# Finer-grained waits at the start of the second and third FFN layers, and an output store split into two halves

A Trainium2 kernel in raw Bass, reviewed for correctness before it was run.

## The reference

~~~python
import numpy as np
import jax
import jax.numpy as jnp
def _softmax(x, axis=-1):
    return jax.nn.softmax(x, axis=axis)
def _gelu(x):
    return jax.nn.gelu(x, approximate=True)
def _silu(x):
    return jax.nn.silu(x)
def _sigmoid(x):
    return jax.nn.sigmoid(x)
def _layernorm(x, axis=-1, eps=1e-05):
    m = jnp.mean(x, axis=axis, keepdims=True)
    v = jnp.var(x, axis=axis, keepdims=True)
    return (x - m) / jnp.sqrt(v + eps)
def _scatter_add(tgt, idx, src, axis=0):
    return tgt.at[idx].add(src)
def _segment_sum(src, seg, n):
    return jax.ops.segment_sum(src, seg, n)
kernel_name = 'mk_seq_preln_d1_jaxref_r4_5b5533'
def setup_inputs(seed: int=0):
    np.random.seed(seed)
    _w = jnp.asarray
    def _L0_attn_setup():
        import jax, jax.numpy as jnp
        import numpy as np
        H = 16
        def _pairwise_l2(pos):
            sq = jnp.sum((pos[:, :, None, :] - pos[:, None, :, :]) ** 2, axis=-1)
            safe = jnp.where(sq > 0, sq, 1.0)
            return jnp.where(sq > 0, jnp.sqrt(safe), 0.0)
        key = jax.random.key(seed)
        ks = jax.random.split(key, 12)
        B, S, D = (2, 512, 256)
        init = lambda k, shape: jax.random.normal(k, shape, dtype=jnp.float32) * 0.02
        return {'x': jax.random.normal(ks[0], (B, S, D), dtype=jnp.float32), 'wq': init(ks[1], (D, D)), 'bq': init(ks[2], (D,)), 'wk': init(ks[3], (D, D)), 'bk': init(ks[4], (D,)), 'wv': init(ks[5], (D, D)), 'bv': init(ks[6], (D,)), 'wo': init(ks[7], (D, D)), 'bo': init(ks[8], (D,)), 'w3d': init(ks[9], (3, D)), 'b3d': init(ks[10], (3,))}
    _L0_attn_in = _L0_attn_setup()
    def _L0_ffn_setup():
        import jax, jax.numpy as jnp
        import numpy as np
        import math
        D_IN = 256
        FEATURES = (1024, 1024, 256)
        BATCH, SEQ = (8, 512)
        def _conn_dense(kernel_bool, x):
            w = jnp.where(kernel_bool, jnp.float32(1.0), jnp.float32(-1.0))
            return x @ w
        key = jax.random.key(seed)
        kx, kk0, kk1, kk2 = jax.random.split(key, 4)
        x = jax.random.normal(kx, (BATCH, SEQ, D_IN), dtype=jnp.float32)
        k0 = jax.random.randint(kk0, (2 * D_IN, FEATURES[0]), 0, 2).astype(jnp.bool_)
        k1 = jax.random.randint(kk1, (FEATURES[0], FEATURES[1]), 0, 2).astype(jnp.bool_)
        k2 = jax.random.randint(kk2, (FEATURES[1], FEATURES[2]), 0, 2).astype(jnp.bool_)
        s0 = jnp.asarray(1.0 / math.sqrt(2 * D_IN), dtype=jnp.float32)
        s1 = jnp.asarray(1.0 / math.sqrt(FEATURES[0]), dtype=jnp.float32)
        s2 = jnp.asarray(1.0 / math.sqrt(FEATURES[1]), dtype=jnp.float32)
        return {'x': x, 'k0': k0, 'k1': k1, 'k2': k2, 's0': s0, 's1': s1, 's2': s2}
    _L0_ffn_in = _L0_ffn_setup()
    _d = {'L0_attn_x': _L0_attn_in['x'], 'L0_attn_wq': _L0_attn_in['wq'], 'L0_attn_bq': _L0_attn_in['bq'], 'L0_attn_wk': _L0_attn_in['wk'], 'L0_attn_bk': _L0_attn_in['bk'], 'L0_attn_wv': _L0_attn_in['wv'], 'L0_attn_bv': _L0_attn_in['bv'], 'L0_attn_wo': _L0_attn_in['wo'], 'L0_attn_bo': _L0_attn_in['bo'], 'L0_attn_w3d': _L0_attn_in['w3d'], 'L0_attn_b3d': _L0_attn_in['b3d'], 'L0_ffn_k0': _L0_ffn_in['k0'], 'L0_ffn_k1': _L0_ffn_in['k1'], 'L0_ffn_k2': _L0_ffn_in['k2'], 'L0_ffn_s0': _L0_ffn_in['s0'], 'L0_ffn_s1': _L0_ffn_in['s1'], 'L0_ffn_s2': _L0_ffn_in['s2']}
    _x0 = _d['L0_attn_x']
    _d['L0_attn_x'] = jax.random.normal(jax.random.fold_in(jax.random.key(seed), 1), (8, 512, 256), dtype=_x0.dtype)
    del _x0
    return _d
def reference(L0_attn_x, L0_attn_wq, L0_attn_bq, L0_attn_wk, L0_attn_bk, L0_attn_wv, L0_attn_bv, L0_attn_wo, L0_attn_bo, L0_attn_w3d, L0_attn_b3d, L0_ffn_k0, L0_ffn_k1, L0_ffn_k2, L0_ffn_s0, L0_ffn_s1, L0_ffn_s2):
    def _L0_attn_ref(x, wq, bq, wk, bk, wv, bv, wo, bo, w3d, b3d):
        import jax, jax.numpy as jnp
        import numpy as np
        H = 16
        def _pairwise_l2(pos):
            sq = jnp.sum((pos[:, :, None, :] - pos[:, None, :, :]) ** 2, axis=-1)
            safe = jnp.where(sq > 0, sq, 1.0)
            return jnp.where(sq > 0, jnp.sqrt(safe), 0.0)
        B, S, D = x.shape
        hd = D // H
        scale = 1.0 / hd ** 0.5
        V = (x @ wv.T + bv).reshape(B, S, H, hd).transpose(0, 2, 1, 3)
        pos = x @ w3d.T + b3d
        dist = _pairwise_l2(pos)
        scores = -dist[:, None, :, :] * scale
        causal = jnp.triu(jnp.ones((S, S), dtype=bool), k=1)
        scores = jnp.where(causal[None, None], -jnp.inf, scores)
        attn = jax.nn.softmax(scores, axis=-1)
        attn = jnp.nan_to_num(attn, nan=0.0)
        out = jnp.einsum('bhqk,bhkd->bhqd', attn, V)
        out = out.transpose(0, 2, 1, 3).reshape(B, S, D)
        return out @ wo.T + bo
    def _L0_ffn_ref(x, k0, k1, k2, s0, s1, s2):
        import jax, jax.numpy as jnp
        import numpy as np
        import math
        D_IN = 256
        FEATURES = (1024, 1024, 256)
        BATCH, SEQ = (8, 512)
        def _conn_dense(kernel_bool, x):
            w = jnp.where(kernel_bool, jnp.float32(1.0), jnp.float32(-1.0))
            return x @ w
        h = jnp.concatenate([x, -x], axis=-1)
        h = s0 * _conn_dense(k0, h)
        h = jax.nn.relu(h) * 2
        h = s1 * _conn_dense(k1, h)
        h = jax.nn.relu(h) * 2
        h = s2 * _conn_dense(k2, h)
        return h
    x = L0_attn_x
    x = x + _L0_attn_ref(_layernorm(x, axis=-1), L0_attn_wq, L0_attn_bq, L0_attn_wk, L0_attn_bk, L0_attn_wv, L0_attn_bv, L0_attn_wo, L0_attn_bo, L0_attn_w3d, L0_attn_b3d)
    x = x + _L0_ffn_ref(_layernorm(x, axis=-1), L0_ffn_k0, L0_ffn_k1, L0_ffn_k2, L0_ffn_s0, L0_ffn_s1, L0_ffn_s2)
    return x
_drawn_inputs = setup_inputs
def setup_inputs(seed=0):
    import zlib
    import numpy as np
    out = dict(_drawn_inputs(seed))
    spreads = {}
    factors = {'L0_attn_wv': 4.824,
     'L0_attn_bv': 8.0,
     'L0_attn_wo': 4.188,
     'L0_attn_bo': 3.003,
     'L0_attn_w3d': 8.0,
     'L0_attn_b3d': 8.0}
    for name, (base, spread) in spreads.items():
        noise = np.random.default_rng([zlib.crc32(name.encode()), seed]).standard_normal(out[name].shape)
        drawn = base * np.exp(spread * noise) if base else spread * noise
        out[name] = jnp.asarray(drawn.astype(out[name].dtype))
    for name, factor in factors.items():
        out[name] = (out[name] * factor).astype(out[name].dtype)
    return out
~~~

## The kernel before

This version passed the check below.

~~~python
from contextlib import ExitStack
import concourse.bass as bass
from concourse import mybir
ALU = mybir.AluOpType
ACT = mybir.ActivationFunctionType
F32 = mybir.dt.float32
F16 = mybir.dt.float16
BF16 = mybir.dt.bfloat16
U8 = mybir.dt.uint8
P = 128
HEADS = 16
EPS = 1e-5
TINY = 2.0 ** -100
XN_SCALE = 2.0 ** 10
W0_SCALE = 2.0 ** -4
W1_SCALE = 2.0 ** -10
OUT_SCALE = 2.0 ** 4 * 4.0
FBANKS = 3
def block_kernel(nc, x, wv, bv, wo, bo, w3d, b3d, k0, k1, k2, s0, s1, s2, out):
    BATCHES, SEQ, D = x.shape
    FF = k1.shape[0]
    NT = SEQ // P
    ND = D // P
    NF = FF // P
    COORDS = w3d.shape[0]
    PARTS = 3
    SCORE_SCALE = 1.0 / (D // HEADS) ** 0.5
    USES = 2 * NF + NT // 2
    VC = D + COORDS
    ROW = [sum(SEQ - j * P for j in range(kt)) for kt in range(NT)]
    NS = ROW[-1] + SEQ - (NT - 1) * P
    CHUNKS = [(0, SEQ), (SEQ, NS)]
    assert USES % FBANKS == 0 and FF == k0.shape[1] and k0.shape[0] == 2 * D
    with ExitStack() as ctx:
        def sb(name, shape, dt):
            return ctx.enter_context(nc.sbuf_tensor(name, shape, dt))
        def psum(name, shape, dt=F32):
            return ctx.enter_context(nc.psum_tensor(name, shape, dt))
        def sem(name):
            return ctx.enter_context(nc.semaphore(name))
        ident = sb("ident", [P, P], F32)
        ident16 = sb("ident16", [P, P], F16)
        identb = sb("identb", [P, P], BF16)
        causal = sb("causal", [P, P], F32)
        pick = sb("pick", [PARTS * COORDS, COORDS, P], BF16)
        neg_half = sb("neg_half", [P, NT], F32)
        wo_rows = sb("wo_rows", [P, ND, D], F32)
        wv_rows = sb("wv_rows", [P, ND, D], F32)
        small_rows = sb("small_rows", [ND * (COORDS + 1), P], F32)
        small_cols = sb("small_cols", [P, ND * (COORDS + 1)], F32)
        bv_wide = sb("bv_wide", [P, ND, P], F32)
        wo_t = sb("wo_t", [P, ND, D], F32)
        wvo = sb("wvo", [P, ND, VC], F32)
        bo_wide = sb("bo_wide", [P, D], F32)
        v_bias = sb("v_bias", [P, D], F32)
        b3d_wide = sb("b3d_wide", [P, COORDS], F32)
        scales = sb("scales", [P, 3], F32)
        signs = sb("signs", [P, 2], F32)
        magnitudes = sb("magnitudes", [P, 2], F32)
        w_factors = sb("w_factors", [P, 3], F32)
        out_factor = sb("out_factor", [P, 2], F32)
        k0_bits = sb("k0_bits", [P, 2 * ND, FF], U8)
        k1_bits = sb("k1_bits", [P, NF, FF], U8)
        k2_bits = sb("k2_bits", [P, NF, D], U8)
        w0_diff = sb("w0_diff", [P, ND, FF], F16)
        w0 = sb("w0", [P, ND, FF], F16)
        w1 = sb("w1", [P, NF, FF], F16)
        w2 = sb("w2", [P, NF, D], F16)
        x_in = sb("x_in", [P, NT, D], F32)
        x_keep = sb("x_keep", [P, NT, D], F32)
        stats1 = sb("stats1", [P, NT, 6], F32)
        mean1 = sb("mean1", [P, NT], F32)
        part1 = sb("part1", [P, 4, NT], F32)
        ve1 = sb("ve1", [P, NT], F32)
        rstd1 = sb("rstd1", [P, NT], F32)
        xn1 = sb("xn1", [P, NT, D], F32)
        xn1_t = sb("xn1_t", [P, ND, SEQ], F32)
        v = sb("v", [P, NT, D + 1], F32)
        pos = sb("pos", [P, NT, COORDS], F32)
        pos_neg = sb("pos_neg", [P, NT, COORDS], F32)
        pos_rest = sb("pos_rest", [P, 2, NT, COORDS], F32)
        pos_parts = sb("pos_parts", [P, NT, PARTS, COORDS], BF16)
        pos_t = sb("pos_t", [PARTS * COORDS, SEQ], BF16)
        square = sb("square", [P, COORDS, NS], F32)
        sum_xy = sb("sum_xy", [P, NS], F32)
        sum_xyz = sb("sum_xyz", [P, NS], F32)
        dist = sb("dist", [P, NS], F32)
        probs = sb("probs", [P, NS], F32)
        rsum = sb("rsum", [P, NT], F32)
        x1_new = sb("x1_new", [P, NT, D], F32)
        x1_cur = sb("x1_cur", [P, NT, D], F32)
        stats2 = sb("stats2", [P, NT, 6], F32)
        mean2 = sb("mean2", [P, NT], F32)
        part2 = sb("part2", [P, 4, NT], F32)
        ve2 = sb("ve2", [P, NT], F32)
        rstd2 = sb("rstd2", [P, NT], F32)
        xn2 = sb("xn2", [P, NT, D], F32)
        xn2_hi = sb("xn2_hi", [P, NT, D], F16)
        xn2_lo = sb("xn2_lo", [P, NT, D], F16)
        h_t = sb("h_t", [P, 2, ND, SEQ], F16)
        r0 = sb("r0", [P, 2, NF, SEQ], F16)
        r1 = sb("r1", [P, 2, NF, SEQ], F16)
        y = sb("y", [P, NT, D], F32)
        fbank = [psum(f"fbank{i}", [P, 512]) for i in range(FBANKS)]
        coord_bank = [psum(f"coord_bank{c}", [P, SEQ]) for c in range(COORDS)]
        mbank = [psum(f"mbank{i}", [P, 512]) for i in range(2)]
        small_loaded = sem("small_loaded")
        wo_loaded = sem("wo_loaded")
        wv_loaded = sem("wv_loaded")
        rows_loaded = sem("rows_loaded")
        scales_loaded = sem("scales_loaded")
        k0_loaded = sem("k0_loaded")
        k1_loaded = sem("k1_loaded")
        k2_loaded = sem("k2_loaded")
        filled = sem("filled")
        ident_made = sem("ident_made")
        consts_made = sem("consts_made")
        ones_made = sem("ones_made")
        wo_turned = sem("wo_turned")
        wo_t_made = sem("wo_t_made")
        small_turned = sem("small_turned")
        small_made = sem("small_made")
        bv_spread = sem("bv_spread")
        wvo_summed = sem("wvo_summed")
        wvo_made = sem("wvo_made")
        signs_made = sem("signs_made")
        factors_made = sem("factors_made")
        out_factor_made = sem("out_factor_made")
        w0_diffed = sem("w0_diffed")
        w0_made = sem("w0_made")
        w1_made = sem("w1_made")
        w2_made = sem("w2_made")
        x_loaded = sem("x_loaded")
        keep_loaded = sem("keep_loaded")
        stats1_done = sem("stats1_done")
        part1_done = sem("part1_done")
        ve1_done = sem("ve1_done")
        rstd1_done = sem("rstd1_done")
        xn1_done = sem("xn1_done")
        xn1_turned = sem("xn1_turned")
        xn1_t_even = sem("xn1_t_even")
        xn1_t_odd = sem("xn1_t_odd")
        v_summed = sem("v_summed")
        v_done = sem("v_done")
        pos_done = sem("pos_done")
        pos_neg_done = sem("pos_neg_done")
        split_done = sem("split_done")
        pos_turned = sem("pos_turned")
        pos_t_done = sem("pos_t_done")
        coords_spread = sem("coords_spread")
        squares_done = sem("squares_done")
        sum_xy_done = sem("sum_xy_done")
        sum_xyz_done = sem("sum_xyz_done")
        dist_done = sem("dist_done")
        exp_done = sem("exp_done")
        masked = sem("masked")
        attn_summed = sem("attn_summed")
        rsum_done = sem("rsum_done")
        x1_done = sem("x1_done")
        x1_moved = sem("x1_moved")
        stats2_done = sem("stats2_done")
        part2_done = sem("part2_done")
        ve2_done = sem("ve2_done")
        rstd2_done = sem("rstd2_done")
        xn2_done = sem("xn2_done")
        hi_done = sem("hi_done")
        lo_done = sem("lo_done")
        xn2_turned = sem("xn2_turned")
        h_hi_done = sem("h_hi_done")
        h_lo_done = sem("h_lo_done")
        bank_summed = sem("bank_summed")
        relu_hi_done = sem("relu_hi_done")
        bank_free = sem("bank_free")
        y_stored = sem("y_stored")
        block = ctx.enter_context(nc.Block())
        def tokens(dram, i):
            return dram[i].rearrange("(t p) d -> p t d", p=P)
        def spread(vector):
            return vector.rearrange("(a n) -> a n", a=1).to_broadcast([P, vector.shape[0]])
        @block.sync
        def _(sp):
            def load_x(i):
                if not (isinstance(i, int) and i == 0):
                    sp.wait_ge(xn1_done, i * NT)
                sp.dma_start(x_in[:, :, :], tokens(x, i)).then_inc(x_loaded, 16)
            def load_keep(i):
                if not (isinstance(i, int) and i == 0):
                    sp.wait_ge(x1_done, i * NT)
                sp.dma_start(x_keep[:, :, :], tokens(x, i)).then_inc(keep_loaded, 16)
            def move_x1(i):
                sp.dma_start(x1_cur[:, :, :], x1_new[:, :, :]).then_inc(x1_moved, 16)
            def store_y(n):
                sp.wait_ge(bank_free, n * USES + USES + FBANKS)
                sp.dma_start(tokens(out, n), y[:, :, :]).then_inc(y_stored, 16)
            load_x(0)
            sp.dma_start(wo_rows[:, :, :], wo.rearrange("(c p) d -> p c d", p=P)).then_inc(wo_loaded, 16)
            sp.dma_start(wv_rows[:, :, :], wv.rearrange("(c p) d -> p c d", p=P)).then_inc(wv_loaded, 16)
            sp.dma_start(k1_bits[:, :, :], k1.rearrange("(c p) f -> p c f", p=P)).then_inc(k1_loaded, 16)
            sp.dma_start(k0_bits[:, :, :], k0.rearrange("(c p) f -> p c f", p=P)).then_inc(k0_loaded, 16)
            sp.dma_start(k2_bits[:, :, :], k2.rearrange("(c p) f -> p c f", p=P)).then_inc(k2_loaded, 16)
            load_keep(0)
            load_x(1)
            load_keep(1)
            move_x1(0)
            load_x(2)
            def body(n, keep, ahead):
                if ahead:
                    load_x(n + 3)
                if keep:
                    load_keep(n + 2)
                store_y(n)
                sp.wait_ge(y_stored, n * 16 + 16)
                sp.wait_ge(x1_done, n * NT + 2 * NT)
                move_x1(n + 1)
            with sp.Fori(0, BATCHES - 3) as n:
                body(n, True, True)
            body(BATCHES - 3, True, False)
            body(BATCHES - 2, False, False)
            store_y(BATCHES - 1)
            sp.wait_ge(y_stored, BATCHES * 16)
        @block.gpsimd
        def _(pool):
            def rstd1_of(i):
                pool.wait_ge(ve1_done, i * 1 + 1)
                nc.gpsimd.tensor_tensor(rstd1[:, :], ve1[:, :], neg_half[:, :], ALU.pow).then_inc(rstd1_done, 1)
            def rstd2_of(i):
                pool.wait_ge(ve2_done, i * 1 + 1)
                nc.gpsimd.tensor_tensor(rstd2[:, :], ve2[:, :], neg_half[:, :], ALU.pow).then_inc(rstd2_done, 1)
            def mask(i):
                for kt in range(NT):
                    pool.wait_ge(exp_done, i * 2 + (1 if kt == 0 else 2))
                    diagonal = probs[:, ROW[kt]:ROW[kt] + P]
                    nc.gpsimd.tensor_tensor(diagonal, diagonal, causal[:, :], ALU.mult).then_inc(masked, 1)
            def low_part(i):
                for t in range(NT):
                    pool.wait_ge(hi_done, i * NT + t + 1)
                    nc.gpsimd.tensor_tensor(xn2_lo[:, t, :], xn2[:, t, :], xn2_hi[:, t, :],
                                            ALU.subtract).then_inc(lo_done, 1)
            nc.gpsimd.memset(ident[:, :], 0.0).then_inc(filled, 1)
            nc.gpsimd.memset(neg_half[:, :], -0.5).then_inc(filled, 1)
            nc.gpsimd.memset(causal[:, :], 1.0).then_inc(filled, 1)
            nc.gpsimd.memset(pick[:, :, :], 0.0).then_inc(filled, 1)
            pool.wait_ge(filled, 1)
            nc.gpsimd.affine_select(out=ident[:, :], in_=ident[:, :], compare_op=ALU.not_equal, fill=1.0, base=0,
                                    pattern=[[-1, P]], channel_multiplier=1).then_inc(ident_made, 1)
            pool.wait_ge(ident_made, 1)
            nc.gpsimd.tensor_copy(identb[:, :], ident[:, :]).then_inc(ident_made, 1)
            nc.gpsimd.tensor_copy(ident16[:, :], ident[:, :]).then_inc(ident_made, 1)
            rstd1_of(0)
            pool.wait_ge(filled, 4)
            nc.gpsimd.affine_select(out=causal[:, :], in_=causal[:, :], compare_op=ALU.is_ge, fill=0.0, base=0,
                                    pattern=[[1, P]], channel_multiplier=-1).then_inc(consts_made, 1)
            for part in range(PARTS):
                pool.wait_ge(consts_made, 1 + part)
                nc.gpsimd.affine_select(out=pick[:, :, :], in_=pick[:, :, :], compare_op=ALU.not_equal, fill=1.0,
                                        base=-COORDS * part, pattern=[[-1, COORDS], [0, P]],
                                        channel_multiplier=1).then_inc(consts_made, 1)
            pool.wait_ge(k1_loaded, 16)
            pool.wait_ge(factors_made, 3)
            for c in range(NF // 2):
                nc.gpsimd.tensor_scalar(w1[:, c, :], k1_bits[:, c, :], w_factors[:, 1:2], w_factors[:, 2:3],
                                        ALU.mult, ALU.add).then_inc(w1_made, 1)
            mask(0)
            rstd1_of(1)
            rstd2_of(0)
            low_part(0)
            pool.wait_ge(k2_loaded, 16)
            nc.gpsimd.tensor_scalar(w2[:, :, :], k2_bits[:, :, :], 2.0, -1.0, ALU.mult, ALU.add).then_inc(w2_made, 1)
            def body(n, ahead):
                if ahead:
                    rstd1_of(n + 2)
                mask(n + 1)
                rstd2_of(n + 1)
                low_part(n + 1)
            with pool.Fori(0, BATCHES - 2) as n:
                body(n, True)
            body(BATCHES - 2, False)
        @block.scalar
        def _(act):
            def turn_even(i):
                act.wait_ge(xn1_turned, i * ND + 1)
                if not (isinstance(i, int) and i == 0):
                    act.wait_ge(v_summed, i * NT)
                nc.scalar.activation(xn1_t[:, 0, :], mbank[0][:, :], ACT.Copy).then_inc(xn1_t_even, 1)
            def pos_t_out(i):
                act.wait_ge(pos_turned, i * 1 + 1)
                if not (isinstance(i, int) and i == 0):
                    act.wait_ge(coords_spread, i * 1)
                pt = mbank[0][0:PARTS * COORDS, 0:SEQ // 2].bitcast(BF16)
                nc.scalar.activation(pos_t[:, :], pt, ACT.Copy).then_inc(pos_t_done, 1)
            def squares(i, kt):
                if kt == 0:
                    act.wait_ge(coords_spread, i * 1 + 1)
                    act.wait_ge(pos_neg_done, i * 1 + 1)
                    if not (isinstance(i, int) and i == 0):
                        act.wait_ge(sum_xyz_done, i * 2)
                n = SEQ - kt * P
                for c in range(COORDS):
                    last = nc.scalar.activation(square[:, c, ROW[kt]:ROW[kt] + n], coord_bank[c][:, kt * P:SEQ],
                                                ACT.Square, bias=pos_neg[:, kt, c:c + 1])
                last.then_inc(squares_done, 1)
            def distance(i, h):
                act.wait_ge(sum_xyz_done, i * 2 + h + 1)
                a, b = CHUNKS[h]
                nc.scalar.activation(dist[:, a:b], sum_xyz[:, a:b], ACT.Sqrt).then_inc(dist_done, 1)
            def exponent(i, h):
                act.wait_ge(dist_done, i * 2 + h + 1)
                if h == 0 and not (isinstance(i, int) and i == 0):
                    act.wait_ge(attn_summed, i * NT)
                a, b = CHUNKS[h]
                nc.scalar.activation(probs[:, a:b], dist[:, a:b], ACT.Exp, scale=-SCORE_SCALE).then_inc(exp_done, 1)
            def high_part(i):
                for t in range(NT):
                    act.wait_ge(xn2_done, i * NT + t + 1)
                    if t == 0 and not (isinstance(i, int) and i == 0):
                        act.wait_ge(xn2_turned, i * 2)
                    nc.scalar.activation(xn2_hi[:, t, :], xn2[:, t, :], ACT.Copy).then_inc(hi_done, 1)
            def h_hi_out(i):
                act.wait_ge(xn2_turned, i * 2 + 1)
                nc.scalar.activation(h_t[:, 0, :, :], mbank[0][:, :].bitcast(F16), ACT.Copy).then_inc(h_hi_done, 1)
            def relu_hi(n, use):
                act.wait_ge(bank_summed, n * USES + use + 1)
                r = r0 if use < NF else r1
                nc.scalar.activation(r[:, 0, use % NF, :], fbank[use % FBANKS][:, :], ACT.Relu)\
                    .then_inc(relu_hi_done, 1)
            act.dma_start(small_rows[0:COORDS, :], w3d[:, 0:P]).then_inc(small_loaded, 16)
            act.dma_start(small_rows[COORDS:2 * COORDS, :], w3d[:, P:D]).then_inc(small_loaded, 16)
            act.dma_start(small_rows[2 * COORDS:, :], bv.rearrange("(c p) -> c p", p=P)).then_inc(small_loaded, 16)
            for j, s in enumerate((s0, s1, s2)):
                act.dma_start(scales[:, j:j + 1], spread(s)).then_inc(scales_loaded, 16)
            act.dma_start(bo_wide[:, :], spread(bo)).then_inc(rows_loaded, 16)
            act.dma_start(b3d_wide[:, :], spread(b3d)).then_inc(rows_loaded, 16)
            for c in range(ND):
                act.wait_ge(wo_turned, c + 1)
                nc.scalar.activation(wo_t[:, c, :], mbank[c][:, 0:D], ACT.Copy).then_inc(wo_t_made, 1)
            turn_even(0)
            act.wait_ge(k1_loaded, 16)
            act.wait_ge(factors_made, 3)
            for c in range(NF // 2, NF):
                nc.scalar.activation(w1[:, c, :], k1_bits[:, c, :], ACT.Identity, bias=w_factors[:, 2:3],
                                     scale=w_factors[:, 1:2]).then_inc(w1_made, 1)
            pos_t_out(0)
            for kt in range(NT):
                squares(0, kt)
            for h in range(2):
                distance(0, h)
            for h in range(2):
                exponent(0, h)
            high_part(0)
            turn_even(1)
            h_hi_out(0)
            def body(n, attention, ahead):
                relu_hi(n, 0)
                relu_hi(n, 1)
                if attention:
                    pos_t_out(n + 1)
                for m in range(2, NF):
                    relu_hi(n, m)
                if attention:
                    squares(n + 1, 0)
                relu_hi(n, NF)
                if attention:
                    squares(n + 1, 1)
                    squares(n + 1, 2)
                relu_hi(n, NF + 1)
                if attention:
                    squares(n + 1, 3)
                    distance(n + 1, 0)
                relu_hi(n, NF + 2)
                if attention:
                    distance(n + 1, 1)
                    exponent(n + 1, 0)
                relu_hi(n, NF + 3)
                if attention:
                    exponent(n + 1, 1)
                relu_hi(n, NF + 4)
                relu_hi(n, NF + 5)
                relu_hi(n, NF + 6)
                if attention:
                    high_part(n + 1)
                if ahead:
                    turn_even(n + 2)
                relu_hi(n, NF + 7)
                if attention:
                    h_hi_out(n + 1)
            with act.Fori(0, BATCHES - 2) as n:
                body(n, True, True)
            body(BATCHES - 2, True, False)
            body(BATCHES - 1, False, False)
        @block.vector
        def _(dve):
            def moments(i, stats, stats_done, mean, ve, part, part_done, scale, ve_done):
                dve.wait_ge(stats_done, i * NT + NT)
                nc.vector.tensor_tensor(part[:, 0, :], stats[:, :, 1], stats[:, :, 4], ALU.add).then_inc(part_done, 1)
                nc.vector.tensor_tensor(part[:, 1, :], stats[:, :, 1], stats[:, :, 4], ALU.subtract)\
                    .then_inc(part_done, 1)
                nc.vector.scalar_tensor_tensor(out=part[:, 2, :], in0=stats[:, :, 2], scalar=D * EPS,
                                               in1=stats[:, :, 5], op0=ALU.add, op1=ALU.add).then_inc(part_done, 1)
                dve.wait_ge(part_done, i * 5 + 2)
                nc.vector.scalar_tensor_tensor(out=part[:, 3, :], in0=part[:, 1, :], scalar=0.25 * scale,
                                               in1=part[:, 1, :], op0=ALU.mult, op1=ALU.mult).then_inc(part_done, 1)
                nc.vector.tensor_scalar(mean[:, :], part[:, 0, :], 0.5, None, ALU.mult).then_inc(part_done, 1)
                dve.wait_ge(part_done, i * 5 + 4)
                nc.vector.scalar_tensor_tensor(out=ve[:, :], in0=part[:, 2, :], scalar=scale / D,
                                               in1=part[:, 3, :], op0=ALU.mult, op1=ALU.add).then_inc(ve_done, 1)
            def ln1(i):
                dve.wait_ge(x_loaded, i * 16 + 16)
                for t in range(NT):
                    nc.vector.bn_stats(stats1[:, t, :], x_in[:, t, :]).then_inc(stats1_done, 1)
                moments(i, stats1, stats1_done, mean1, ve1, part1, part1_done, 1.0, ve1_done)
            def normalize1(i):
                dve.wait_ge(rstd1_done, i * 1 + 1)
                dve.wait_ge(part1_done, i * 5 + 5)
                if not (isinstance(i, int) and i == 0):
                    dve.wait_ge(xn1_turned, i * ND)
                for t in range(NT):
                    nc.vector.tensor_scalar(xn1[:, t, :], x_in[:, t, :], mean1[:, t:t + 1], rstd1[:, t:t + 1],
                                            ALU.subtract, ALU.mult).then_inc(xn1_done, 1)
            def turn_odd(i):
                dve.wait_ge(xn1_turned, i * ND + 2)
                if not (isinstance(i, int) and i == 0):
                    dve.wait_ge(v_summed, i * NT)
                nc.vector.tensor_copy(xn1_t[:, 1, :], mbank[1][:, :]).then_inc(xn1_t_odd, 1)
            def v_out(i, t):
                dve.wait_ge(v_summed, i * NT + t + 1)
                if t == 0 and not (isinstance(i, int) and i == 0):
                    dve.wait_ge(attn_summed, i * NT)
                    dve.wait_ge(squares_done, i * NT)
                nc.vector.tensor_tensor(pos[:, t, :], mbank[t % 2][:, D:VC], b3d_wide[:, :], ALU.add)\
                    .then_inc(pos_done, 1)
                nc.vector.tensor_tensor(v[:, t, 0:D], mbank[t % 2][:, 0:D], v_bias[:, :], ALU.add)\
                    .then_inc(v_done, 1)
            def split_pos(i):
                dve.wait_ge(pos_done, i * NT + NT)
                nc.vector.tensor_scalar(pos_neg[:, :, :], pos[:, :, :], -1.0, None, ALU.mult).then_inc(pos_neg_done, 1)
                nc.vector.tensor_copy(pos_parts[:, :, 0, :], pos[:, :, :]).then_inc(split_done, 1)
                dve.wait_ge(split_done, i * 5 + 1)
                nc.vector.tensor_tensor(pos_rest[:, 0], pos[:, :, :], pos_parts[:, :, 0, :], ALU.subtract)\
                    .then_inc(split_done, 1)
                dve.wait_ge(split_done, i * 5 + 2)
                nc.vector.tensor_copy(pos_parts[:, :, 1, :], pos_rest[:, 0]).then_inc(split_done, 1)
                dve.wait_ge(split_done, i * 5 + 3)
                nc.vector.tensor_tensor(pos_rest[:, 1], pos_rest[:, 0], pos_parts[:, :, 1, :], ALU.subtract)\
                    .then_inc(split_done, 1)
                dve.wait_ge(split_done, i * 5 + 4)
                nc.vector.tensor_copy(pos_parts[:, :, 2, :], pos_rest[:, 1]).then_inc(split_done, 1)
            def sums(i, h):
                a, b = CHUNKS[h]
                dve.wait_ge(squares_done, i * NT + (1 if h == 0 else NT))
                nc.vector.scalar_tensor_tensor(out=sum_xy[:, a:b], in0=square[:, 0, a:b], scalar=TINY,
                                               in1=square[:, 1, a:b], op0=ALU.max, op1=ALU.add)\
                    .then_inc(sum_xy_done, 1)
                dve.wait_ge(sum_xy_done, i * 2 + h + 1)
                nc.vector.tensor_tensor(sum_xyz[:, a:b], sum_xy[:, a:b], square[:, 2, a:b], ALU.add)\
                    .then_inc(sum_xyz_done, 1)
            def residual(i, t):
                dve.wait_ge(attn_summed, i * NT + t + 1)
                nc.vector.reciprocal(rsum[:, t:t + 1], mbank[t % 2][:, D:D + 1]).then_inc(rsum_done, 1)
                if t == 0:
                    dve.wait_ge(keep_loaded, i * 16 + 16)
                    if not (isinstance(i, int) and i == 0):
                        dve.wait_ge(x1_moved, i * 16)
                dve.wait_ge(rsum_done, i * NT + t + 1)
                nc.vector.scalar_tensor_tensor(out=x1_new[:, t, :], in0=mbank[t % 2][:, 0:D], scalar=rsum[:, t:t + 1],
                                               in1=x_keep[:, t, :], op0=ALU.mult, op1=ALU.add).then_inc(x1_done, 1)
            def ln2_stats(i, t):
                dve.wait_ge(x1_done, i * NT + t + 1)
                nc.vector.bn_stats(stats2[:, t, :], x1_new[:, t, :]).then_inc(stats2_done, 1)
            def ln2_var(i):
                moments(i, stats2, stats2_done, mean2, ve2, part2, part2_done, XN_SCALE ** -2, ve2_done)
            def normalize2(i):
                dve.wait_ge(rstd2_done, i * 1 + 1)
                dve.wait_ge(part2_done, i * 5 + 5)
                if not (isinstance(i, int) and i == 0):
                    dve.wait_ge(lo_done, i * NT)
                for t in range(NT):
                    nc.vector.tensor_scalar(xn2[:, t, :], x1_new[:, t, :], mean2[:, t:t + 1], rstd2[:, t:t + 1],
                                            ALU.subtract, ALU.mult).then_inc(xn2_done, 1)
            def h_lo_out(i):
                dve.wait_ge(xn2_turned, i * 2 + 2)
                nc.vector.tensor_copy(h_t[:, 1, :, :], mbank[1][:, :].bitcast(F16)).then_inc(h_lo_done, 1)
            def relu_lo(n, use):
                r = r0 if use < NF else r1
                dve.wait_ge(relu_hi_done, n * 2 * NF + use + 1)
                nc.vector.scalar_tensor_tensor(out=r[:, 1, use % NF, :], in0=fbank[use % FBANKS][:, :], scalar=0.0,
                                               in1=r[:, 0, use % NF, :], op0=ALU.max, op1=ALU.subtract)\
                    .then_inc(bank_free, 1)
            def finish(n, half):
                use = 2 * NF + half
                dve.wait_ge(bank_summed, n * USES + use + 1)
                if half == 0:
                    dve.wait_ge(x1_moved, n * 16 + 16)
                t = 2 * half
                z = fbank[use % FBANKS][:, :].rearrange("p (t d) -> p t d", d=D)
                nc.vector.scalar_tensor_tensor(out=y[:, t:t + 2, :], in0=z, scalar=out_factor[:, 1:2],
                                               in1=x1_cur[:, t:t + 2, :], op0=ALU.mult, op1=ALU.add)\
                    .then_inc(bank_free, 1)
            ln1(0)
            nc.vector.memset(v[:, :, D:D + 1], 1.0).then_inc(bank_free, FBANKS)
            dve.wait_ge(small_turned, 1)
            nc.vector.tensor_copy(small_cols[:, :], fbank[0][:, 0:ND * (COORDS + 1)]).then_inc(small_made, 1)
            dve.wait_ge(small_made, 1)
            for c in range(ND):
                nc.vector.tensor_copy(wvo[:, c, D:VC], small_cols[:, c * COORDS:(c + 1) * COORDS])
                j = ND * COORDS + c
                nc.vector.tensor_copy(bv_wide[:, c, :], small_cols[:, j:j + 1].to_broadcast([P, P]))\
                    .then_inc(bv_spread, 1)
            normalize1(0)
            for c in range(ND):
                dve.wait_ge(wvo_summed, c + 1)
                nc.vector.tensor_copy(wvo[:, c, 0:D], fbank[1 + c][:, 0:D]).then_inc(wvo_made, 1)
            turn_odd(0)
            dve.wait_ge(wvo_summed, ND + 1)
            dve.wait_ge(rows_loaded, 32)
            nc.vector.tensor_tensor(v_bias[:, :], fbank[0][:, 0:D], bo_wide[:, :], ALU.add).then_inc(wvo_made, 1)
            dve.wait_ge(scales_loaded, 48)
            nc.vector.tensor_scalar(signs[:, :], scales[:, 0:2], 0.0, 2.0, ALU.is_ge, ALU.mult).then_inc(signs_made, 1)
            dve.wait_ge(signs_made, 1)
            nc.vector.tensor_scalar(signs[:, :], signs[:, :], -1.0, None, ALU.add).then_inc(signs_made, 1)
            dve.wait_ge(signs_made, 2)
            nc.vector.tensor_tensor(magnitudes[:, :], scales[:, 0:2], signs[:, :], ALU.mult).then_inc(signs_made, 1)
            nc.vector.tensor_scalar(w_factors[:, 0:1], signs[:, 0:1], 2.0 * W0_SCALE, None, ALU.mult)\
                .then_inc(factors_made, 1)
            nc.vector.tensor_scalar(w_factors[:, 1:2], signs[:, 1:2], 2.0 * W1_SCALE, None, ALU.mult)\
                .then_inc(factors_made, 1)
            nc.vector.tensor_scalar(w_factors[:, 2:3], signs[:, 1:2], -W1_SCALE, None, ALU.mult)\
                .then_inc(factors_made, 1)
            dve.wait_ge(wvo_made, ND + 1)
            for t in range(NT):
                v_out(0, t)
            split_pos(0)
            dve.wait_ge(k0_loaded, 16)
            nc.vector.tensor_tensor(w0_diff[:, :, :], k0_bits[:, 0:ND, :], k0_bits[:, ND:2 * ND, :], ALU.subtract)\
                .then_inc(w0_diffed, 1)
            dve.wait_ge(w0_diffed, 1)
            dve.wait_ge(factors_made, 3)
            nc.vector.tensor_scalar(w0[:, :, :], w0_diff[:, :, :], w_factors[:, 0:1], None, ALU.mult)\
                .then_inc(w0_made, 1)
            dve.wait_ge(signs_made, 3)
            nc.vector.scalar_tensor_tensor(out=out_factor[:, 0:1], in0=magnitudes[:, 0:1], scalar=OUT_SCALE,
                                           in1=magnitudes[:, 1:2], op0=ALU.mult, op1=ALU.mult)\
                .then_inc(out_factor_made, 1)
            dve.wait_ge(out_factor_made, 1)
            nc.vector.tensor_tensor(out_factor[:, 1:2], out_factor[:, 0:1], scales[:, 2:3], ALU.mult)\
                .then_inc(out_factor_made, 1)
            sums(0, 0)
            sums(0, 1)
            ln1(1)
            normalize1(1)
            for t in range(NT):
                residual(0, t)
                ln2_stats(0, t)
            ln2_var(0)
            turn_odd(1)
            normalize2(0)
            h_lo_out(0)
            for t in range(NT):
                v_out(1, t)
            split_pos(1)
            dve.wait_ge(out_factor_made, 2)
            def body(n, attention, ahead):
                for m in range(NF + 1):
                    relu_lo(n, m)
                if attention:
                    sums(n + 1, 0)
                if ahead:
                    ln1(n + 2)
                relu_lo(n, NF + 1)
                if attention:
                    sums(n + 1, 1)
                relu_lo(n, NF + 2)
                if ahead:
                    normalize1(n + 2)
                relu_lo(n, NF + 3)
                relu_lo(n, NF + 4)
                if attention:
                    for t in range(NT):
                        residual(n + 1, t)
                    relu_lo(n, NF + 5)
                    for t in range(NT):
                        ln2_stats(n + 1, t)
                    ln2_var(n + 1)
                    relu_lo(n, NF + 6)
                    if ahead:
                        turn_odd(n + 2)
                    normalize2(n + 1)
                else:
                    relu_lo(n, NF + 5)
                    relu_lo(n, NF + 6)
                relu_lo(n, NF + 7)
                if attention:
                    h_lo_out(n + 1)
                finish(n, 0)
                if ahead:
                    for t in range(NT):
                        v_out(n + 2, t)
                    split_pos(n + 2)
                finish(n, 1)
            with dve.Fori(0, BATCHES - 2) as n:
                body(n, True, True)
            body(BATCHES - 2, True, False)
            body(BATCHES - 1, False, False)
        @block.tensor
        def _(pe):
            def turn_xn1(i):
                pe.wait_ge(xn1_done, i * NT + NT)
                for c in range(ND):
                    for t in range(NT):
                        last = nc.tensor.transpose(mbank[c][:, t * P:(t + 1) * P], xn1[:, t, c * P:(c + 1) * P],
                                                   ident[:, :])
                    last.then_inc(xn1_turned, 1)
            def values(i, t):
                if t == 0:
                    pe.wait_ge(xn1_t_even, i * 1 + 1)
                    pe.wait_ge(xn1_t_odd, i * 1 + 1)
                if t >= 2:
                    pe.wait_ge(v_done, i * NT + t - 1)
                for c in range(ND):
                    last = nc.tensor.matmul(mbank[t % 2][:, 0:VC], xn1_t[:, c, t * P:(t + 1) * P], wvo[:, c, :],
                                            start=(c == 0), stop=(c == ND - 1))
                last.then_inc(v_summed, 1)
            def turn_pos(i):
                pe.wait_ge(split_done, i * 5 + 5)
                pe.wait_ge(v_done, i * NT + NT)
                pt = mbank[0][0:PARTS * COORDS, 0:SEQ // 2].bitcast(BF16)
                for t in range(NT):
                    last = nc.tensor.transpose(pt[:, t * P:(t + 1) * P],
                                               pos_parts[:, t].rearrange("p a c -> p (a c)"), identb[:, :])
                last.then_inc(pos_turned, 1)
            def spread_coords(i):
                pe.wait_ge(pos_t_done, i * 1 + 1)
                if not (isinstance(i, int) and i == 0):
                    pe.wait_ge(squares_done, i * NT)
                for c in range(COORDS):
                    last = nc.tensor.matmul(coord_bank[c][:, :], pick[:, c, :], pos_t[:, :], start=True, stop=True)
                last.then_inc(coords_spread, 1)
            def attend(i, qt):
                pe.wait_ge(masked, i * NT + qt + 1)
                if qt == 0:
                    pe.wait_ge(pos_t_done, i * 1 + 1)
                if qt >= 2:
                    pe.wait_ge(x1_done, i * NT + qt - 1)
                for kt in range(qt + 1):
                    col = ROW[kt] + (qt - kt) * P
                    last = nc.tensor.matmul(mbank[qt % 2][:, 0:D + 1], probs[:, col:col + P], v[:, kt, :],
                                            start=(kt == 0), stop=(kt == qt))
                last.then_inc(attn_summed, 1)
            def turn_xn2(i):
                for part, source, done in ((0, xn2_hi, hi_done), (1, xn2_lo, lo_done)):
                    pe.wait_ge(done, i * NT + NT)
                    turned = mbank[part][:, :].bitcast(F16)
                    for c in range(ND):
                        for t in range(NT):
                            at = c * SEQ + t * P
                            last = nc.tensor.transpose(turned[:, at:at + P], source[:, t, c * P:(c + 1) * P],
                                                       ident16[:, :])
                    last.then_inc(xn2_turned, 1)
            def hidden(n, use, weights, source, k_tiles):
                pe.wait_ge(bank_free, n * USES + use + 1)
                m = use % NF
                for k in range(k_tiles):
                    for part in range(2):
                        last = nc.tensor.matmul(fbank[use % FBANKS][:, :], weights[:, k, m * P:(m + 1) * P],
                                                source[:, part, k, :], start=(k == 0 and part == 0),
                                                stop=(k == k_tiles - 1 and part == 1))
                last.then_inc(bank_summed, 1)
            def layer0(n, m):
                if m == 0:
                    pe.wait_ge(h_hi_done, n * 1 + 1)
                    pe.wait_ge(h_lo_done, n * 1 + 1)
                hidden(n, m, w0, h_t, ND)
            def layer1(n, m):
                if m == 0:
                    pe.wait_ge(bank_free, n * USES + NF + FBANKS)
                hidden(n, NF + m, w1, r0, NF)
            def layer2(n, half):
                use = 2 * NF + half
                if half == 0:
                    pe.wait_ge(bank_free, n * USES + 2 * NF + FBANKS)
                else:
                    pe.wait_ge(bank_free, n * USES + use + 1)
                for s in range(2):
                    t = 2 * half + s
                    for k in range(NF):
                        for part in range(2):
                            last = nc.tensor.matmul(fbank[use % FBANKS][:, s * D:(s + 1) * D],
                                                    r1[:, part, k, t * P:(t + 1) * P], w2[:, k, :],
                                                    start=(k == 0 and part == 0), stop=(k == NF - 1 and part == 1))
                last.then_inc(bank_summed, 1)
            pe.wait_ge(ident_made, 1)
            pe.wait_ge(small_loaded, 48)
            nc.tensor.transpose(fbank[0][:, 0:ND * (COORDS + 1)], small_rows[:, :],
                                ident[0:ND * (COORDS + 1), 0:ND * (COORDS + 1)]).then_inc(small_turned, 1)
            pe.wait_ge(wo_loaded, 16)
            for c in range(ND):
                for o in range(ND):
                    last = nc.tensor.transpose(mbank[c][:, o * P:(o + 1) * P], wo_rows[:, o, c * P:(c + 1) * P],
                                               ident[:, :])
                last.then_inc(wo_turned, 1)
            pe.wait_ge(wv_loaded, 16)
            pe.wait_ge(wo_t_made, ND)
            for c in range(ND):
                for j in range(ND):
                    last = nc.tensor.matmul(fbank[1 + c][:, 0:D], wv_rows[:, j, c * P:(c + 1) * P], wo_t[:, j, :],
                                            start=(j == 0), stop=(j == ND - 1))
                last.then_inc(wvo_summed, 1)
            turn_xn1(0)
            pe.wait_ge(bv_spread, ND)
            for j in range(ND):
                last = nc.tensor.matmul(fbank[0][:, 0:D], bv_wide[:, j, :], wo_t[:, j, :],
                                        start=(j == 0), stop=(j == ND - 1))
            last.then_inc(wvo_summed, 1)
            pe.wait_ge(wvo_made, ND)
            for t in range(NT):
                values(0, t)
            pe.wait_ge(ident_made, 3)
            turn_pos(0)
            pe.wait_ge(consts_made, 1 + PARTS)
            spread_coords(0)
            for qt in range(NT):
                attend(0, qt)
            pe.wait_ge(x1_done, NT)
            turn_xn1(1)
            pe.wait_ge(xn1_t_even, 2)
            pe.wait_ge(xn1_t_odd, 2)
            turn_xn2(0)
            pe.wait_ge(h_hi_done, 1)
            pe.wait_ge(h_lo_done, 1)
            for t in range(NT):
                values(1, t)
            pe.wait_ge(w0_made, 1)
            pe.wait_ge(w1_made, NF)
            pe.wait_ge(w2_made, 1)
            def body(n, attention, ahead):
                layer0(n, 0)
                if attention:
                    turn_pos(n + 1)
                layer0(n, 1)
                layer0(n, 2)
                if attention:
                    spread_coords(n + 1)
                for m in range(3, NF):
                    layer0(n, m)
                for m in range(0, 6):
                    layer1(n, m)
                if attention:
                    for qt in range(NT):
                        attend(n + 1, qt)
                layer1(n, 6)
                if ahead:
                    pe.wait_ge(x1_done, n * NT + 2 * NT)
                    turn_xn1(n + 2)
                layer1(n, 7)
                if attention:
                    if ahead:
                        pe.wait_ge(xn1_t_even, n * 1 + 3)
                        pe.wait_ge(xn1_t_odd, n * 1 + 3)
                    turn_xn2(n + 1)
                layer2(n, 0)
                if ahead:
                    pe.wait_ge(h_hi_done, n * 1 + 2)
                    pe.wait_ge(h_lo_done, n * 1 + 2)
                    for t in range(NT):
                        values(n + 2, t)
                layer2(n, 1)
            with pe.Fori(0, BATCHES - 2) as n:
                body(n, True, True)
            body(BATCHES - 2, True, False)
            body(BATCHES - 1, False, False)
INPUTS = ["L0_attn_x", "L0_attn_wv", "L0_attn_bv", "L0_attn_wo", "L0_attn_bo", "L0_attn_w3d", "L0_attn_b3d",
          "L0_ffn_k0", "L0_ffn_k1", "L0_ffn_k2", "L0_ffn_s0", "L0_ffn_s1", "L0_ffn_s2"]
def kernel(**inputs):
    import numpy as np
    import concourse.bacc as bacc
    from concourse.bass_utils import run_bass_kernel_spmd
    nc = bacc.Bacc("TRN2", target_bir_lowering=False, num_devices=1)
    arrays, args = {}, []
    for name in INPUTS:
        a = np.ascontiguousarray(inputs[name])
        if a.ndim == 0:
            a = a.reshape(1)
        arrays[name + "_dram"] = a
        args.append(nc.dram_tensor(name + "_dram", a.shape, mybir.dt.from_np(a.dtype), kind="ExternalInput").ap())
    shape = inputs["L0_attn_x"].shape
    args.append(nc.dram_tensor("out_dram", shape, F32, kind="ExternalOutput").ap())
    block_kernel(nc, *args)
    result = run_bass_kernel_spmd(nc, [arrays], core_ids=[0])
    return result.results[0]["out_dram"]
~~~

## The change

The change shortens three stalls in the pipelined loop. The first output tile of FFN layers 1 and 2 now begins accumulating as soon as its bank is free and the first hidden slices are ready, waiting for later slices one by one inside the accumulation group instead of for the whole previous layer. Each batch's output is stored as two DMAs, so the first half leaves while the second is still being computed; the `y_stored` counts double to match.

~~~diff
--- before.py
+++ after.py
@@ -189,10 +189,12 @@
                 sp.dma_start(x_keep[:, :, :], tokens(x, i)).then_inc(keep_loaded, 16)
             def move_x1(i):
                 sp.dma_start(x1_cur[:, :, :], x1_new[:, :, :]).then_inc(x1_moved, 16)
             def store_y(n):
-                sp.wait_ge(bank_free, n * USES + USES + FBANKS)
-                sp.dma_start(tokens(out, n), y[:, :, :]).then_inc(y_stored, 16)
+                for half in range(2):
+                    sp.wait_ge(bank_free, n * USES + 2 * NF + half + 1 + FBANKS)
+                    t = 2 * half
+                    sp.dma_start(tokens(out, n)[:, t:t + 2, :], y[:, t:t + 2, :]).then_inc(y_stored, 16)
             load_x(0)
             sp.dma_start(wo_rows[:, :, :], wo.rearrange("(c p) d -> p c d", p=P)).then_inc(wo_loaded, 16)
             sp.dma_start(wv_rows[:, :, :], wv.rearrange("(c p) d -> p c d", p=P)).then_inc(wv_loaded, 16)
             sp.dma_start(k1_bits[:, :, :], k1.rearrange("(c p) f -> p c f", p=P)).then_inc(k1_loaded, 16)
@@ -208,17 +210,17 @@
                     load_x(n + 3)
                 if keep:
                     load_keep(n + 2)
                 store_y(n)
-                sp.wait_ge(y_stored, n * 16 + 16)
+                sp.wait_ge(y_stored, n * 32 + 32)
                 sp.wait_ge(x1_done, n * NT + 2 * NT)
                 move_x1(n + 1)
             with sp.Fori(0, BATCHES - 3) as n:
                 body(n, True, True)
             body(BATCHES - 3, True, False)
             body(BATCHES - 2, False, False)
             store_y(BATCHES - 1)
-            sp.wait_ge(y_stored, BATCHES * 16)
+            sp.wait_ge(y_stored, BATCHES * 32)
         @block.gpsimd
         def _(pool):
             def rstd1_of(i):
                 pool.wait_ge(ve1_done, i * 1 + 1)
@@ -655,11 +657,14 @@
                             last = nc.tensor.transpose(turned[:, at:at + P], source[:, t, c * P:(c + 1) * P],
                                                        ident16[:, :])
                     last.then_inc(xn2_turned, 1)
             def hidden(n, use, weights, source, k_tiles):
-                pe.wait_ge(bank_free, n * USES + use + 1)
                 m = use % NF
+                if m or weights is w0:
+                    pe.wait_ge(bank_free, n * USES + use + 1)
                 for k in range(k_tiles):
+                    if weights is w1 and m == 0:
+                        pe.wait_ge(bank_free, n * USES + max(k, use - FBANKS) + 1 + FBANKS)
                     for part in range(2):
                         last = nc.tensor.matmul(fbank[use % FBANKS][:, :], weights[:, k, m * P:(m + 1) * P],
                                                 source[:, part, k, :], start=(k == 0 and part == 0),
                                                 stop=(k == k_tiles - 1 and part == 1))
@@ -669,20 +674,18 @@
                     pe.wait_ge(h_hi_done, n * 1 + 1)
                     pe.wait_ge(h_lo_done, n * 1 + 1)
                 hidden(n, m, w0, h_t, ND)
             def layer1(n, m):
-                if m == 0:
-                    pe.wait_ge(bank_free, n * USES + NF + FBANKS)
                 hidden(n, NF + m, w1, r0, NF)
             def layer2(n, half):
                 use = 2 * NF + half
-                if half == 0:
-                    pe.wait_ge(bank_free, n * USES + 2 * NF + FBANKS)
-                else:
+                if half == 1:
                     pe.wait_ge(bank_free, n * USES + use + 1)
                 for s in range(2):
                     t = 2 * half + s
                     for k in range(NF):
+                        if half == 0 and s == 0:
+                            pe.wait_ge(bank_free, n * USES + NF + max(k, NF - FBANKS) + 1 + FBANKS)
                         for part in range(2):
                             last = nc.tensor.matmul(fbank[use % FBANKS][:, s * D:(s + 1) * D],
                                                     r1[:, part, k, t * P:(t + 1) * P], w2[:, k, :],
                                                     start=(k == 0 and part == 0), stop=(k == NF - 1 and part == 1))
~~~

## The check

The check is the build for the chip, then a run in the instruction-level simulator with its race detector on. The run must end, and the outputs must be finite and agree with the reference within bounds. The ways it can end:

A. it passes
B. a data race: two accesses to the same memory (SBUF, PSUM or DRAM) that nothing orders, a PSUM bank conflict among them
C. a semaphore race: a wait that different increments can meet, or an increment or clear that is not ordered with a wait and can change what the wait sees
D. deadlock or hang: instructions wait on each other for ever, whether the build finds the cycle, the simulator stops, or the run times out
E. NaN or inf turns up in an output or on the way
F. wrong values: finite, but they differ from the reference by more than the check allows
G. a read of memory that was never written or still holds another tile's data, or an access out of bounds
H. the build refuses the kernel: no space, an operand or instruction that the hardware rules do not allow, or a check of the builder such as low-precision accumulation
I. the chip stops the program with an error

## The review, before the run

With the given shapes, NT=4, ND=2, NF=8, USES=18 and FBANKS=3. Only the vector engine increments `bank_free`. The ones-memset adds 3, then each `relu_lo` or `finish` adds 1, so after use u of batch n the value is `18n + u + 4`.

**Layer 1, first tile (use 8, bank 2).** `hidden` skips its entry wait when `m == 0` and the weights are `w1`. In its place each k waits for `n * USES + max(k, use - FBANKS) + 1 + FBANKS`.
- For k=0..5 this is 18n+9, meaning use 5 is drained. Use 5 is the previous owner of bank 2, so the `start` matmul cannot collide with a reader. Slices 0..5 of `r0` are also complete.
- For k=6 it is 18n+10 (use 6), and for k=7 it is 18n+11 (use 7).
- `relu_lo` waits on `relu_hi_done` before adding to `bank_free`, so both precision parts of a slice are covered.
- While the group is open, ScalarE and VectorE may read banks 0 and 1 and write `r0` slices 6 and 7. Those are different banks and disjoint addresses.

**Layer 1, later tiles.** They keep `n * USES + use + 1`, which frees the bank. The tensor queue has already passed the use-7 wait, so all of `r0` is ready.

**Layer 2, half 0 (use 16, bank 1).** The wait is `n * USES + NF + max(k, NF - FBANKS) + 1 + FBANKS`.
- For k≤5 it is 18n+17, meaning use 13, the previous owner of bank 1. For k=6 and k=7 it is uses 14 and 15.
- `r1` slice k comes from use 8+k, so every slice is ready before it is read. Here `r1` is the stationary operand, and the wait precedes the whole matmul call, weight load included.
- The s=1 group follows all eight waits. Half 1 (bank 2) still waits for 18n+18, which is use 14.

**Accumulation groups.** The Trainium skill's PSUM page says a `first_mm` matmul clears written-bits over its whole bank and quadrants. No other matmul is issued inside either opened group, and s=0 ends before s=1 starts. The waits do not disturb the partial sums, and the arithmetic order is unchanged.

**Lost transitive ordering.** On the tensor queue, only the matmuls ahead of the k=7 wait run with less knowledge than before. They touch `fbank`, `r0` or `r1`, and constant weights. `attend`, `turn_xn1` and `values` come after the same final counts as before. A new batch's `relu_hi` still waits on `bank_summed`, which follows the old batch's reads of `r0` and `r1`.

**Deadlock.** Uses 6 and 7 are issued before layer 1 starts, and use 15 before layer 2. ScalarE and VectorE drain them without needing use 8 or 16: `relu_lo(n, NF + 7)` precedes `finish(n, 0)`, and its prerequisites `turn_odd` and `normalize2` do not depend on layer 2.

**Output store.** The waits are 18n+20 and 18n+21, exactly `finish(n, 0)` and `finish(n, 1)`. The first DMA reads `y[:, 0:2]` while `finish(n, 1)` writes `y[:, 2:4]`; these are disjoint. The DRAM rows are 0..255 and 256..511 of the batch, also disjoint.

**Reuse of `y` and `x1_cur`.** SP waits `n * 32 + 32` before `move_x1(n + 1)`, and `finish(n+1, 0)` waits for that move through `x1_moved`. Both halves have therefore been read before `y` is overwritten. `move_x1` also follows the half-1 wait, so both reads of `x1_cur` are finished.

**`y_stored` counts.** Two DMAs share the semaphore. The Trainium skill's DMA page warns that an intermediate count does not identify which transfer landed. Every wait here asks for the full total, with no later store in flight, so only both completions meet it. `scales_loaded` already used this pattern. The final wait is 8×32=256, equal to all increments.

**Build.** The DRAM slice is `[128, 2, 256]` on both sides. `weights is w0` and `weights is w1` compare the same tensor objects, and `max` sees Python integers only. No memory is added.

The place that deserves the least trust is the static slice `tokens(out, n)[:, t:t + 2, :]` on an access pattern with a runtime offset, which the earlier version did not use. It is an ordinary slice after a rearrange that already worked with that offset.

Chances: A 0.93, B 0.02, C 0.015, D 0.01, E 0.002, F 0.005, G 0.003, H 0.014, I 0.001.

Forecast: A

## The result

The version passed the check.

## Which parts matter

Each of these was run through the same check:

- the change without its part at lines 193 to 194 (from `sp.wait_ge(bank_free, n * USES + USES + FBANKS)`) of the kernel before: deadlocked ("DeadlockException: Deadlock detected! / simulate(): machine quiescent with 19 timeline(s) still parked — deadlock: /   core 0 I-1456: parked on DeviceAcquire { device: Engine { engine: PE, component: WAIT_STAGE }, role: OTHER, parts: DeviceParts { mask: 65535, mode: 0 } }")
- the change without its part at lines 212 to 212 (from `sp.wait_ge(y_stored, n * 16 + 16)`) of the kernel before: failed with a semaphore race ("SemaphoreRace: SP (I-2242) waits for semaphore $167 y_stored >= 16, which can be met by SP (I-100) (incremented it to 16) and also by SP (I-108) (incremented it to 32): on hardware the wait may pass after either.")
- the change without its part at lines 659 to 662 (from `pe.wait_ge(bank_free, n * USES + use + 1)`) of the kernel before: failed with a data race ("RaceCondition: Single-core race (core 0) / READ(r0) without proper synchronization with prior op WRITE(r0) which is Activation instruction #46, but this READ is only synchronized with Activation instructions through #45. / Prior Instruction I-367 : ACT Activation wait:S[bank_summed]>=R[Activation_tmp_364] out=[dt.float16@r0_set+3072:[[8192, 128], [1, 512]]] in=[dt.float32@fbank0_set:[[512, 128], [1, 512]], 0, 1, 0] func=ActivationFunctionType.Relu  update:S[relu_hi_done]++1")

## Why

**First tile of layer 1.** It starts in bank 2 (use 8), last owned by use 5. It reads `r0` slices 0 to 7, written by uses 0 to 7. Both needs are met by `pe.wait_ge(bank_free, n * USES + max(k, use - FBANKS) + 1 + FBANKS)`. The counter is 18n + u + 4 after use u is drained. For k=0..5 the wait is 18n+9 (use 5 drained), for k=6 it is 18n+10, and for k=7 it is 18n+11. Because `relu_lo` waits on `relu_hi_done`, the counter covers both halves of a slice.

The run without the part at lines 659 to 662 shows that the per-k waits do real work. `hidden` then has only its entry wait, 18n+9, while the old `layer1` wait is gone as well. The tool reports a read of `r0` against the write at offset 3072 from `fbank0`.
- A row of `r0` has 2·8·512 = 8192 elements, and 3072 = 6·512, so the write is slice 6 of the high part. Use 6 is in bank 0.
- ScalarE has eight `dma_start` calls. `relu_hi(0, 6)` is its 38th activation: 30 before the loop, then uses 0 and 1, `pos_t_out`, and uses 2 to 6. If the tool counts the DMA starts, 8 + 38 = 46, the number it prints. Instruction 45 is then use 5, exactly what 18n+9 guarantees.

**The `max` in that wait.** With `k` alone, k=0 would wait for 18n+4. Layer 0's last tile waited only for 18n+8 (use 4), so the `start` matmul could enter bank 2 while use 5 was still being drained. Not run.

**Layer 2, half 0.** The same form gives 18n+17 for k≤5 (use 13, last owner of bank 1), then uses 14 and 15. This part was not left out in any run shown, so its necessity rests on reading. The same holds for `store_y`'s second wait, 18n+21.

**Store counts.** Each batch now adds 32 to `y_stored`, and both the stores and the wait behind them must change together.
- With the old wait, `n * 16 + 16`, the tool names two increments, to 16 and to 32, that could meet `y_stored >= 16`. Either half could be the one that landed.
- With the old single store and the new wait, SP in trip 0 adds 16 and then waits for 32. The next store, in trip 1, stands behind that wait on SP itself, so SP waits for itself. `move_x1(1)` stands behind it too.
- By reading, the vector engine then stops in trip 1 at `residual(2, 0)`, which waits for `x1_moved` 32. The tensor engine stops in the same trip at `attend(2, 2)`, which waits for `x1_done` 9 from that residual. The tool prints a parked PE instruction, I-1456, but does not show its place in the code or name SP.

**Reuse of `y` and `x1_cur`.** `sp.wait_ge(y_stored, n * 32 + 32)` asks for everything issued so far, then `move_x1(n + 1)` follows, and `finish(n + 1, 0)` waits on `x1_moved`. Both halves of `y` have therefore been read before it is rewritten. `move_x1` also follows the wait for `finish(n, 1)`, so `x1_cur` is no longer needed.

**Numerics.** The `start` and `stop` flags and the order of the matmuls are unchanged, and no other matmul falls inside either opened group.

The evidence does not settle whether the change is faster; no timing is shown.

## On a chip

The pass says nothing of speed, and no chip run is shown, so the gain from the earlier starts and split stores is open. For the store ordering, the Trainium skill's DMA page supports waiting for the full increment: only the full count means that all data has landed, and intermediate values do not tell which bytes have. That the waits ask for full totals rests on the code.

## The review in hindsight

The review was right, and the deciding step was turning `bank_free` into a formula, "the value is `18n + u + 4`", and reading each new wait as a named use. That showed k=0..5 guarded by use 5 (bank and slices together) and k=6 and k=7 by uses 6 and 7. The run without the per-k waits failed on slice 6, the first slice that 18n+9 does not cover.

Its treatment of `y_stored` was also borne out. It said that two DMAs share the semaphore, that an intermediate count does not identify which transfer landed, and that every wait asks for the full total; the run with the old `n * 16 + 16` failed on exactly that ambiguity.

It did not consider the pairing of the changed lines, for example that the new 32-step wait would leave SP waiting on itself if the store stayed single. That was not needed for the forecast. Its least trusted place, the slice of a DRAM pattern with a runtime offset, was a build question that reading could not fully close; the build accepted it.

## What to carry to other kernels

When one coarse wait is split into waits inside an accumulation group, write the counter as a formula and check two things at each step: that the bank's last reader is done, and that the slice about to be read is written. A wait that frees the bank need not cover all the operands, as the run without the per-k waits shows. When one DMA becomes two on the same semaphore, change every threshold with it, wait for the full total of all that was issued, and check that no later DMA on that semaphore can change what the wait sees: a threshold left low can be ambiguous, and one raised without the second DMA can leave the issuing engine waiting for a DMA that stands behind its own wait.
